# A change to a kernel

A Trainium2 kernel in raw Bass. Each change is traced through the code before it is run; then its result is given, and at the end why.

## The inputs

The reference program's inputs, by name, type and shape:

~~~text
L0_attn_x: float32 [4, 512, 128]
L0_attn_w_q: float32 [128, 128]
L0_attn_w_k: float32 [128, 128]
L0_attn_w_v: float32 [128, 128]
L0_attn_w_o: float32 [128, 128]
L0_ffn_router_w: float32 [8, 128]
L0_ffn_router_b: float32 [8]
L0_ffn_expert_w: float32 [8, 128, 128]
L0_ffn_expert_b: float32 [8, 128]
L0_c: float32 [4, 128]
L0_wmod: float32 [128, 768]
~~~

## The kernel

This version passes the check below.

~~~python
from contextlib import ExitStack
import concourse.bass as bass
from concourse import mybir
F32 = mybir.dt.float32
BF16 = mybir.dt.bfloat16
ALU = mybir.AluOpType
ACT = mybir.ActivationFunctionType
AX_X = mybir.AxisListType.X
B, S, D = 4, 512, 128
H, HD, E = 16, 8, 8
P = 128
NT = S // P
G = 4
UB = H // G
NU = B * UB
TU = G * NT
TILES = NU * TU
PARTS = 3
ROWS = PARTS * PARTS * HD
PAD = 96
MROW = 96
SLOT = 2 * HD
EPS = 1e-5
SUMMED = 2
BANKS = ((0,), (1,), (2, 3))
TB = G * len(BANKS)
TILE_ORDER = (0, 2, 1, 3)
ST_LAG = 26
PV_LAG = ST_LAG + TU + 1
PV_STEPS = 11
def first_query(j):
    return P * min(j, SUMMED)
def place(j, q):
    return (S - P) * j + q
def bank_step(s):
    n, i = divmod(s, NT)
    return n * len(BANKS) + i if i < len(BANKS) and 0 <= n < NU * G else None
def schedule():
    at = {e: {} for e in ("pe", "act", "dve", "pool", "sp")}
    def put(step, batch, part, **stage):
        for engine, name in stage.items():
            for one in ([name] if isinstance(name, str) else name):
                at[engine].setdefault(step, []).append((one, batch, part))
    period = TILES // B
    for b in range(B):
        r = period * (b - 1) + 9 if b else -40
        put(r - 3, b, 0, dve="ln_stats")
        put(r - 2, b, 0, pool="ln_scale")
        put(r, b, 0, act="ln_apply")
        put(r + 3, b, 0, pe="x_turn")
        put(r + 4, b, 0, act="h_make")
        for n, p in enumerate((5, 7, 13, 15)):
            if b:
                put(r + p, b, n, pe="project")
                put(r + p + 1, b, n, dve="rotate")
            else:
                put(r + 5, b, n, pe="project_first", dve="rotate_first")
        cutter = "pool" if b else "dve"
        for x, o in ((0, 9), (1, 17 if b else 9)):
            put(r + o, b, x, **{cutter: "rope_add"})
            put(r + o + 1, b, x, act="part_one")
            put(r + o + 2, b, x, **{cutter: "rest_one"})
            put(r + o + 3, b, x, act="part_two")
            put(r + o + 4, b, x, **{cutter: "part_three"})
            o = o + 7 if b else o + 1
            queue = "sp" if b or x == 0 else "pool"
            for n, name in enumerate(LOADS):
                put(r + o + 2 * n, b, x, **{queue: name})
        v = r + 37 if b else r + 17
        put(v, b, 0, pe="project_v")
        put(v + 1, b, 0, act="v_make")
    put(-42, 0, 0, dve="silu")
    put(-41, 0, 0, dve="modulation")
    put(-38, 0, 0, pe="gate_make")
    put(-36, 0, 1, pe="gate_make")
    for g in range(2):
        put(-20, 0, g, dve="gate")
    for u in range(NU):
        s = TU * (u + 1)
        put(s, u, 0, pool="max_split")
        put(s + 4, u, 0, pe="max_turn")
        put(s + 4, u, 0, act="max_copy")
        put(s + 4, u, 0, sp="max_load")
    for b in range(B):
        e = period * b
        for w in range(2):
            o = e + TU + PV_LAG + PV_STEPS + 2 * TU * w
            put(o, b, w, act="o_copy")
            put(o + 2, b, w, pe="o_turn")
            put(o + 3, b, w, dve="o_norm")
        o += 4
        put(o, b, 0, pe="n_turn")
        put(o + 1, b, 0, act="n_copy")
        put(o + 2, b, 0, pe="out_project")
        put(o + 3, b, 0, dve="residual")
        put(o + 4, b, 1, dve="ln_stats")
        put(o + 5, b, 1, pool="ln_scale")
        put(o + 7, b, 1, act="ln_apply")
        put(o + 12, b, 1, pe="x_turn")
        put(o + 13, b, 1, act="h_make")
        put(o + 14, b, 0, pe="route")
        put(o + 15, b, 0, act="route_copy")
        put(o + 16, b, 0, pe="route_turn")
        put(o + 17, b, 0, dve="logits")
        put(o + 18, b, 0, act="route_exp")
        put(o + 19, b, 0, dve="choose")
        put(o + 22, b, 0, pe="choice_turn")
        put(o + 23, b, 0, act="choice_copy")
        o = e + 2 * period
        for x, p in enumerate((2, 6, 10, 18, 26, 28, 30, 32)):
            put(o + p, b, x, pe="spread")
            put(o + p + 1, b, x, dve="mask")
            if x == 0:
                put(o + p, b, 0, pe="bias")
            else:
                put(o + p, b, x - 1, pe="expert")
        put(o + p + 2, b, E - 1, pe="expert")
        put(o + p + 3, b, 0, dve="finish", sp="store")
    return at
FILLS = ("x_turn", "project", "project_v", "max_turn", "o_turn", "n_turn", "out_project", "route",
         "route_turn", "choice_turn", "spread")
CUTS = ("rope_add", "rest_one", "part_three")
LOADS = ("load_one", "load_two", "load_three")
def fill_numbers(pe_stages):
    n, order = {}, 0
    for step in sorted(pe_stages):
        for stage in pe_stages[step]:
            if stage[0] in FILLS:
                n[stage] = order
                order += 1
    return n
def numbers(stages, name):
    n = {}
    for step in sorted(stages):
        for stage in stages[step]:
            if stage[0] == name:
                n[stage[1:]] = len(n)
    return n
def reuse(act_stages, fill):
    read_by = {"ln_apply": "x_turn", "o_copy": "o_turn"}
    before, free = None, {}
    for step in sorted(act_stages):
        for stage in act_stages[step]:
            if stage[0] in read_by:
                if before:
                    free[stage] = fill[before] + 1
                before = (read_by[stage[0]], *stage[1:])
    return free
def adaln_block(nc, x, cT, wmod, w_qk, w_v, w_o, rope, ident, identb, kpad, w_route, b_route, ranks,
                w_experts, b_experts, out):
    at = schedule()
    fill = fill_numbers(at["pe"])
    ln_no = numbers(at["act"], "ln_apply")
    xn_free = reuse(at["act"], fill)
    first, last = min(min(v) for v in at.values()), max(max(v) for v in at.values())
    steps = range(first, last + 1)
    with ExitStack() as ctx:
        def sb(name, shape, dt=F32):
            return ctx.enter_context(nc.sbuf_tensor(name, shape, dt))
        def psum(name):
            return ctx.enter_context(nc.psum_tensor(name, [P, 512], F32))
        def sem(name):
            return ctx.enter_context(nc.semaphore(name))
        ident_s = sb("ident_s", [P, P])
        identb_s = sb("identb_s", [P, P], BF16)
        rope_s = sb("rope_s", [P, 4, S])
        wqk_s = sb("wqk_s", [P, 4, P])
        wv_s = sb("wv_s", [P, P])
        wog = sb("wog", [P, B, P])
        wr_s = sb("wr_s", [P, 32])
        br_s = sb("br_s", [P, E])
        ranks_s = sb("ranks_s", [P, E])
        we_s = sb("we_s", [P, E, P])
        be_s = sb("be_s", [P, NT * P])
        ones_w = sb("ones_w", [P, 2, 32])
        minus_half = sb("minus_half", [P, NT])
        c_s = sb("c_s", [P, B])
        c_e = sb("c_e", [P, B])
        silu = sb("silu", [P, B])
        modc = sb("modc", [P, 4, B])
        gate = sb("gate", [P, B * D])
        xs = sb("xs", [P, B, NT, D])
        stats = sb("stats", [P, NT, 6])
        mv = sb("mv", [P, NT, 2])
        lnw = sb("lnw", [P, 3, NT])
        xn = sb("xn", [P, NT, D])
        osum = xn[:, :, :].rearrange("p j d -> p (j d)")
        hT = sb("hT", [P, 2, S])
        rot = sb("rot", [P, 2, S])
        qk = sb("qk", [P, S])
        part = sb("part", [P, 2, PARTS, S], BF16)
        qrows = sb("qrows", [P, 2, H * S], BF16)
        krows = sb("krows", [P, 2, H * S], BF16)
        vals = sb("vals", [P, 2, NT, H, 32])
        negmax = sb("negmax", [P, 2, TU])
        mrest = sb("mrest", [P, TU])
        mparts = sb("mparts", [P, 2, PARTS, TU], BF16)
        mturned = sb("mturned", [PARTS * TU, 2, P], BF16)
        probs = sb("probs", [P, 2, G, place(NT - 1, S)])
        wmod_s = probs[:, 1, 0, 0:6 * D]
        wo_s = probs[:, 1, 1, 0:P]
        upper = sb("upper", [P, G, S])
        dsum = sb("dsum", [P, 2, 2, NT, 8])
        den = sb("den", [P, NT, 8])
        rden = sb("rden", [P, NT, 8])
        on = sb("on", [P, NT, 2, 8, HD])
        onT = sb("onT", [P, S])
        gate_a = onT
        lgT = sb("lgT", [P, P])
        choiceT = lgT
        lg = sb("lg", [P, 4, NT, E])
        rsmall = sb("rsmall", [P, 4, NT])
        choice = sb("choice", [P, NT, 32])
        choiceb = sb("choiceb", [P, NT, E], BF16)
        hm = sb("hm", [P, 2, S])
        s_ps = [psum(f"s_ps{i}") for i in range(3)]
        t_ps = [psum(f"t_ps{i}") for i in range(2)]
        o_ps, y_ps, side = psum("o_ps"), psum("y_ps"), psum("side")
        sideb = side[:, :].bitcast(BF16)
        first_banks = (s_ps[0], s_ps[1], s_ps[2], t_ps[1])
        side4 = side[:, :].rearrange("p (j c) -> p j c", j=NT)
        in_x = [sem(f"in_x{b}") for b in range(B)]
        in_c, in_mod, in_ident, in_qk, in_rope, in_v = (
            sem(n) for n in ("in_c", "in_mod", "in_ident", "in_qk", "in_rope", "in_v"))
        in_wo, in_pad, in_moe = sem("in_wo"), sem("in_pad"), sem("in_moe")
        rows_in = [[sem(f"{n}rows_in{i}") for i in range(2)] for n in "qk"]
        first_k_in = sem("first_k_in")
        max_in = [sem(f"max_in{i}") for i in range(2)]
        stored = sem("stored")
        c_exp, silu_done, mod_made, modc_done, gate_done = (
            sem(n) for n in ("c_exp", "silu_done", "mod_made", "modc_done", "gate_done"))
        fixed_set = sem("fixed_set")
        ln_stats_done, ln_scaled, xn_done = sem("ln_stats_done"), sem("ln_scaled"), sem("xn_done")
        side_full, side_read = sem("side_full"), sem("side_read")
        roped, one_done, rest_done, two_done, three_done = (
            sem(n) for n in ("roped", "one_done", "rest_done", "two_done", "three_done"))
        s_full, max_done, max_parts = (sem(n) for n in ("s_full", "max_done", "max_parts"))
        t_full, exp_done, masked, upper_used, pv_done = (
            sem(n) for n in ("t_full", "exp_done", "masked", "upper_used", "pv_done"))
        o_copied = sem("o_copied")
        lg_done, lg_exp, chosen, weighed = (sem(n) for n in ("lg_done", "lg_exp", "chosen", "weighed"))
        first_made = sem("first_made")
        summed, dsum_set = sem("summed"), sem("dsum_set")
        experts_done, y_read, y_done = sem("experts_done"), sem("y_read"), sem("y_done")
        dve_chain, pool_chain = sem("dve_chain"), sem("pool_chain")
        def sums_to(n):
            return n // NT * SUMMED + sum(j < SUMMED for j in TILE_ORDER[:n % NT + 1])
        def unit(n):
            return n // TU, n % TU // NT, TILE_ORDER[n % NT]
        def diagonal(u, g):
            a = probs[:, u % 2, g, 0:P]
            return bass.AP(a.tensor, a.offset, [a.ap[0], [place(1, P) - place(0, 0), NT], [1, P]])
        def load(queue, b, xq, i):
            rows = (qrows, krows)[xq]
            queue.wait_ge((one_done, two_done, three_done)[i], 2 * b + xq + 1)
            if b >= 2:
                queue.wait_ge(t_full, TB * UB * (b - 1))
            for j in range(PARTS):
                r = HD * (PARTS * i + j if xq == 0 else PARTS * j + i)
                queue.dma_start(rows[r:r + HD, b % 2, :], part[:, xq, i, :]).then_inc(loaded(b, xq)[0], 16)
        def loaded(b, x):
            if (b, x) == (0, 1):
                return first_k_in, 16 * PARTS * PARTS
            return rows_in[x][b % 2], 16 * PARTS * PARTS * (b // 2 + (1 if x == 0 or b % 2 else 0))
        def cut_buffers(b, x):
            return (upper[:, 0:2, :], upper[:, 2, :]) if b == 0 and x == 1 else (rot, qk[:, :])
        def cut(engine, name, b, x):
            turned, whole = cut_buffers(b, x)
            if name == "rope_add":
                if b:
                    engine.wait_ge(side_read, fill["project", b, 2 * x + 1] + 1)
                if b:
                    engine.wait_ge(three_done, 2 * b + x)
                engine.tensor_tensor(whole, turned[:, 0, :], turned[:, 1, :], ALU.add).then_inc(roped, 1)
                engine.wait_ge(roped, 2 * b + x + 1)
            if name == "rest_one":
                engine.wait_ge(one_done, 2 * b + x + 1)
                engine.tensor_tensor(whole, whole, part[:, x, 0, :], ALU.subtract).then_inc(rest_done, 1)
                engine.wait_ge(rest_done, 2 * b + x + 1)
            if name == "part_three":
                engine.wait_ge(two_done, 2 * b + x + 1)
                engine.tensor_tensor(part[:, x, 2, :], whole, part[:, x, 1, :],
                                     ALU.subtract).then_inc(three_done, 1)
        block = ctx.enter_context(nc.Block())
        @block.sync
        def _(sp):
            def token_rows(a, b):
                return a[b].rearrange("(j p) d -> p j d", p=P)
            sp.dma_start(xs[:, 0], token_rows(x, 0)).then_inc(in_x[0], 16)
            sp.dma_start(ident_s[:, :], ident).then_inc(in_ident, 16)
            sp.dma_start(identb_s[:, :], identb).then_inc(in_ident, 16)
            sp.dma_start(wqk_s[:, :, :], w_qk).then_inc(in_qk, 16)
            sp.dma_start(rope_s[:, :, :], rope).then_inc(in_rope, 16)
            sp.dma_start(wv_s[:, :], w_v).then_inc(in_v, 16)
            for i in range(2):
                sp.dma_start(qrows[ROWS:PAD, i, :], kpad[0:PAD - ROWS, :]).then_inc(in_pad, 16)
                sp.dma_start(krows[ROWS:MROW + PARTS, i, :], kpad).then_inc(in_pad, 16)
            sp.dma_start(wo_s, w_o).then_inc(in_wo, 16)
            for b in range(1, B):
                sp.dma_start(xs[:, b], token_rows(x, b)).then_inc(in_x[b], 16)
            for dst, src in ((wr_s[:, :], w_route), (br_s[:, :], b_route), (ranks_s[:, :], ranks),
                             (we_s[:, :, :], w_experts), (be_s[:, :], b_experts)):
                sp.dma_start(dst, src).then_inc(in_moe, 16)
            for s in steps:
                for name, b, p in at["sp"].get(s, []):
                    if name in LOADS:
                        load(sp, b, p, LOADS.index(name))
                    if name == "max_load":
                        sp.wait_ge(side_read, fill["max_turn", b, 0] + 1)
                        h = G * (b % UB)
                        sp.dma_start(qrows[MROW:MROW + PARTS, b // UB % 2, h * S:(h + G) * S],
                                     mturned[:, b % 2, :]).then_inc(max_in[b % 2], 16)
                    if name == "store":
                        sp.wait_ge(y_done, b + 1)
                        sp.dma_start(token_rows(out, b), xs[:, b]).then_inc(stored, 16)
            sp.wait_ge(stored, 16 * B)
        @block.tensor
        def _(pe):
            pe.wait_ge(silu_done, 1)
            pe.wait_ge(in_mod, 16)
            for n, j in enumerate((0, 1, 3, 4)):
                mm = pe.matmul(t_ps[0][:, n * B:(n + 1) * B], wmod_s[:, j * D:(j + 1) * D], silu[:, :],
                               start=(n == 0), stop=True, skip_group_check=True)
            mm.then_inc(mod_made, 1)
            def begin(stage):
                if fill[stage]:
                    pe.wait_ge(side_read, fill[stage])
            def turn(src, stage):
                for j in range(NT):
                    mm = pe.transpose(side[:, j * P:(j + 1) * P], src(j), ident_s[:, :])
                mm.then_inc(side_full, 1)
            def side_stage(stage):
                name, b, p = stage
                if name in FILLS:
                    begin(stage)
                if name == "x_turn":
                    pe.wait_ge(in_ident, 32)
                    for j in range(NT):
                        pe.wait_ge(xn_done, NT * ln_no[b, p] + j + 1)
                        mm = pe.transpose(side[:, j * P:(j + 1) * P], xn[:, j, :], ident_s[:, :])
                    mm.then_inc(side_full, 1)
                if name == "gate_make":
                    bank, j = ((o_ps, 2), (y_ps, 5))[p]
                    for i in range(B):
                        mm = pe.matmul(bank[:, i * D:(i + 1) * D], silu[:, i:i + 1].broadcast_to((P, P)),
                                       wmod_s[:, j * D:(j + 1) * D], start=(i == 0), stop=True,
                                       skip_group_check=True)
                    mm.then_inc(mod_made, 1)
                if name == "project_first":
                    pe.wait_ge(in_qk, 16)
                    pe.wait_ge(side_read, fill["x_turn", b, 0] + 1)
                    pe.matmul(first_banks[p][:, :], wqk_s[:, p, :], hT[:, 0, :], start=True,
                              stop=True).then_inc(first_made, 1)
                if name == "project":
                    pe.wait_ge(in_qk, 16)
                    if p == 0:
                        pe.wait_ge(side_read, fill["x_turn", b, 0] + 1)
                    pe.matmul(side[:, :], wqk_s[:, p, :], hT[:, 0, :], start=True, stop=True).then_inc(side_full, 1)
                if name == "project_v":
                    pe.wait_ge(in_v, 16)
                    for j in range(NT):
                        mm = pe.matmul(side[:, j * P:(j + 1) * P], hT[:, 0, j * P:(j + 1) * P], wv_s[:, :],
                                       start=(j == 0), stop=True, skip_group_check=True)
                    mm.then_inc(side_full, 1)
                if name == "max_turn":
                    pe.wait_ge(max_parts, b + 1)
                    pe.transpose(sideb[0:PARTS * TU, 0:P], mparts[:, b % 2].rearrange("p a t -> p (a t)"),
                                 identb_s[:, :]).then_inc(side_full, 1)
                if name == "o_turn":
                    pe.wait_ge(o_copied, 2 * b + p + 1)
                    turn(lambda j: osum[:, j * P:(j + 1) * P], stage)
                if name == "n_turn":
                    pe.wait_ge(side_read, fill["o_turn", b, 1] + 1)
                    turn(lambda j: on[:, j].rearrange("p w g d -> p (w g d)"), stage)
                if name == "out_project":
                    pe.wait_ge(side_read, fill["n_turn", b, 0] + 1)
                    pe.wait_ge(gate_done, 1)
                    for j in range(NT):
                        mm = pe.matmul(side[:, j * P:(j + 1) * P], onT[:, j * P:(j + 1) * P], wog[:, b, :],
                                       start=(j == 0), stop=True, skip_group_check=True)
                    mm.then_inc(side_full, 1)
                if name == "route":
                    pe.wait_ge(side_read, fill["x_turn", b, 1] + 1)
                    pe.wait_ge(in_moe, 80)
                    for j in range(NT):
                        mm = pe.matmul(side[32 * j:32 * j + 32, 0:P], wr_s[:, :], hT[:, 1, j * P:(j + 1) * P],
                                       start=True, stop=True)
                    mm.then_inc(side_full, 1)
                if name == "route_turn":
                    pe.wait_ge(side_read, fill["route", b, 0] + 1)
                    pe.transpose(side[:, 0:P], lgT[:, :], ident_s[:, :]).then_inc(side_full, 1)
                if name == "choice_turn":
                    pe.wait_ge(chosen, 2 * b + 2)
                    pe.transpose(side[:, 0:P], choice[:, :, :].rearrange("p j e -> p (j e)"),
                                 ident_s[:, :]).then_inc(side_full, 1)
                if name == "bias":
                    pe.wait_ge(side_read, fill["choice_turn", b, 0] + 1)
                    pe.wait_ge(gate_done, 2)
                    if b:
                        pe.wait_ge(y_read, b)
                    pe.matmul(y_ps[:, :], choiceT[:, :], be_s[:, :], start=True, stop=False, skip_group_check=True)
                if name == "spread":
                    for j in range(NT):
                        mm = pe.matmul(side[:, j * P:(j + 1) * P], choiceb[:, j, p:p + 1].broadcast_to((P, P)),
                                       identb_s[:, :], start=(j == 0), stop=True, skip_group_check=True)
                    mm.then_inc(side_full, 1)
                if name == "expert":
                    pe.wait_ge(side_read, fill["spread", b, p] + 1)
                    for j in range(NT):
                        mm = pe.matmul(y_ps[:, j * P:(j + 1) * P], hm[:, p % 2, j * P:(j + 1) * P], we_s[:, p, :],
                                       start=False, stop=(p == E - 1), skip_group_check=True)
                    mm.then_inc(experts_done, 1)
            def score(n):
                u, g, j = unit(n)
                b, h = u // UB, G * (u % UB) + g
                if n % (TILES // B) == 0:
                    pe.wait_ge(in_pad, 64)
                    for xq in range(2):
                        pe.wait_ge(*loaded(b, xq))
                if n >= 3:
                    if unit(n - 3)[2] < SUMMED:
                        pe.wait_ge(summed, sums_to(n - 3))
                    else:
                        pe.wait_ge(max_done, n - 2)
                pe.matmul(s_ps[n % 3][:, :], qrows[0:PAD, b % 2, h * S + j * P:h * S + (j + 1) * P],
                          krows[0:PAD, b % 2, h * S:(h + 1) * S], start=True, stop=True).then_inc(s_full, 1)
            def score_turned(n):
                u, g, k = n // TB, n % TB // len(BANKS), n % len(BANKS)
                b, h = u // UB, G * (u % UB) + g
                if n % TB == 0:
                    pe.wait_ge(max_in[u % 2], 16 * (u // 2 + 1))
                if n >= 2:
                    pe.wait_ge(exp_done, n - 1)
                at_col = 0
                for j in BANKS[k]:
                    q = first_query(j)
                    mm = pe.matmul(t_ps[n % 2][:, at_col:at_col + S - q],
                                   krows[0:MROW + PARTS, b % 2, h * S + j * P:h * S + (j + 1) * P],
                                   qrows[0:MROW + PARTS, b % 2, h * S + q:(h + 1) * S],
                                   start=(at_col == 0), stop=True, skip_group_check=True)
                    at_col += S - q
                mm.then_inc(t_full, 1)
            after = [j for j in range(NT) if j * P > first_query(j)]
            kinds = [("upper", 0)] + [("values", j) for j in range(NT)] + [("after", j) for j in after]
            products = {i * (PV_STEPS - 1) // (len(kinds) - 1): kind for i, kind in enumerate(kinds)}
            def value_step(n):
                u, i = n // TU, n % TU
                b, w, r = u // UB, u % UB // 2, u % 2
                if i == 0:
                    pe.wait_ge(masked, G * (u + 1))
                    pe.wait_ge(fixed_set, 1)
                    pe.wait_ge(gate_done, 1)
                    if r == 0 and u >= 2:
                        pe.wait_ge(o_copied, u // 2)
                    if u % UB == 0:
                        pe.wait_ge(side_read, fill["project_v", b, 0] + 1)
                kind, j = products.get(i, (None, 0))
                for g in range(G):
                    rows = slice(32 * g, 32 * g + 32)
                    if kind == "upper":
                        mm = pe.matmul(o_ps[rows, :], ones_w[:, r, :], upper[:, g, :], start=(r == 0), stop=False,
                                       skip_group_check=True)
                        if g == G - 1:
                            mm.then_inc(upper_used, 1)
                    if kind == "after":
                        q = first_query(j)
                        mm = pe.matmul(o_ps[rows, q:j * P], ones_w[:, r, :],
                                       probs[:, u % 2, g, place(j, q):place(j, j * P)],
                                       start=False, stop=False, skip_group_check=True)
                    if kind == "values":
                        mm = pe.matmul(o_ps[rows, j * P:S], vals[:, b % 2, j, 8 * r + 4 * w + g, :],
                                       probs[:, u % 2, g, place(j, j * P):place(j, S)],
                                       start=False, stop=(j == NT - 1), skip_group_check=True)
                if i == max(products):
                    mm.then_inc(pv_done, 1)
            for s in steps:
                if 0 <= s < TILES:
                    score(s)
                n = bank_step(s - ST_LAG)
                if n is not None:
                    score_turned(n)
                if 0 <= s - PV_LAG < TILES:
                    value_step(s - PV_LAG)
                for stage in at["pe"].get(s, []):
                    side_stage(stage)
        @block.scalar
        def _(act):
            act.dma_start(c_s[:, :], cT).then_inc(in_c, 16)
            act.dma_start(wmod_s, wmod).then_inc(in_mod, 16)
            act.wait_ge(in_c, 16)
            act.activation(c_e[:, :], c_s[:, :], ACT.Exp, scale=-1.0).then_inc(c_exp, 1)
            def side_stage(stage):
                name, b, p = stage
                if name == "ln_apply":
                    n = ln_no[b, p]
                    act.wait_ge(ln_scaled, n + 1)
                    if stage in xn_free:
                        act.wait_ge(side_full, xn_free[stage])
                    for j in range(NT):
                        act.activation(xn[:, j, :], xs[:, b, j, :], ACT.Identity, bias=lnw[:, 2, j:j + 1],
                                       scale=lnw[:, 1, j:j + 1]).then_inc(xn_done, 1)
                if name == "h_make":
                    act.wait_ge(modc_done, 1)
                    act.wait_ge(side_full, fill["x_turn", b, p] + 1)
                    act.activation(hT[:, p, :], side[:, :], ACT.Identity, bias=modc[:, 2 * p, b:b + 1],
                                   scale=modc[:, 2 * p + 1, b:b + 1]).then_inc(side_read, 1)
                if name == "part_one":
                    act.wait_ge(roped, 2 * b + p + 1)
                    if b:
                        act.wait_ge(*loaded(b - 1, p))
                    act.copy(part[:, p, 0, :], cut_buffers(b, p)[1]).then_inc(one_done, 1)
                if name == "part_two":
                    act.wait_ge(rest_done, 2 * b + p + 1)
                    act.copy(part[:, p, 1, :], cut_buffers(b, p)[1]).then_inc(two_done, 1)
                if name == "v_make":
                    act.wait_ge(side_full, fill["project_v", b, 0] + 1)
                    act.wait_ge(fixed_set, 1)
                    if b >= 2:
                        act.wait_ge(pv_done, UB * (b - 1))
                    src = side[:, :].rearrange("p (j r h d) -> p j r h d", j=NT, r=2, h=8)
                    for r in range(2):
                        last_op = act.copy(vals[:, b % 2, :, 8 * r:8 * r + 8, SLOT * r:SLOT * r + HD], src[:, :, r])
                    last_op.then_inc(side_read, 1)
                if name == "max_copy":
                    act.wait_ge(side_full, fill["max_turn", b, 0] + 1)
                    if b >= 2:
                        act.wait_ge(max_in[b % 2], 16 * (b // 2))
                    act.copy(mturned[:, b % 2, :], sideb[0:PARTS * TU, 0:P]).then_inc(side_read, 1)
                if name == "o_copy":
                    act.wait_ge(pv_done, UB * b + 2 * p + 2)
                    act.wait_ge(side_full, xn_free[stage])
                    act.copy(osum, o_ps[:, :]).then_inc(o_copied, 1)
                if name == "n_copy":
                    act.wait_ge(side_full, fill["n_turn", b, 0] + 1)
                    act.copy(onT[:, :], side[:, :]).then_inc(side_read, 1)
                if name == "route_copy":
                    act.wait_ge(side_full, fill["route", b, 0] + 1)
                    act.copy(lgT[:, :], side[:, 0:P]).then_inc(side_read, 1)
                if name == "route_exp":
                    act.wait_ge(lg_done, b + 1)
                    act.activation(lg[:, 2], lg[:, 1], ACT.Exp).then_inc(lg_exp, 1)
                if name == "choice_copy":
                    act.wait_ge(side_full, fill["choice_turn", b, 0] + 1)
                    act.copy(choiceT[:, :], side[:, 0:P]).then_inc(side_read, 1)
            def sum_tile(n):
                u, g, j = unit(n)
                act.wait_ge(max_done, n + 1)
                if n == 0:
                    act.wait_ge(dsum_set, 1)
                if u >= 2 * UB and n % TU == 0:
                    act.wait_ge(side_read, fill["o_turn", u // UB - 2, 1] + 1)
                later = s_ps[n % 3][:, (j + 1) * P:S]
                act.activation(later, later, ACT.Exp, bias=negmax[:, u % 2, NT * g + j:NT * g + j + 1],
                               accum_out=dsum[:, u // UB % 2, u % UB // 2, j, 2 * g + u % 2:2 * g + u % 2 + 1]
                               ).then_inc(summed, 1)
            def exponentials(n):
                u, g, k = n // TB, n % TB // len(BANKS), n % len(BANKS)
                act.wait_ge(t_full, n + 1)
                if n == TB:
                    act.wait_ge(gate_done, 1)
                if n % TB == 0 and u >= 2:
                    act.wait_ge(pv_done, u - 1)
                j, tiles = BANKS[k][0], len(BANKS[k])
                width = S - first_query(j)
                a = probs[:, u % 2, g, place(j, first_query(j)):place(j, S)]
                dst = bass.AP(a.tensor, a.offset, [a.ap[0], [place(1, 0), tiles], [1, width]])
                src = t_ps[n % 2][:, 0:width * tiles].rearrange("p (j q) -> p j q", j=tiles)
                act.activation(dst, src, ACT.Exp).then_inc(exp_done, 1)
            for s in steps:
                n = s - 1
                if 0 <= n < TILES and unit(n)[2] < SUMMED:
                    sum_tile(n)
                for stage in at["act"].get(s, []):
                    side_stage(stage)
                n = bank_step(s - ST_LAG)
                if n is not None:
                    exponentials(n)
        @block.vector
        def _(dve):
            chain = [0]
            def link(ins):
                chain[0] += 1
                ins.then_inc(dve_chain, 1)
                dve.wait_ge(dve_chain, chain[0])
            def side_stage(stage):
                name, b, p = stage
                if name == "silu":
                    dve.wait_ge(c_exp, 1)
                    link(dve.tensor_scalar(c_e[:, :], c_e[:, :], 1.0, None, ALU.add))
                    link(dve.reciprocal(c_e[:, :], c_e[:, :]))
                    dve.tensor_tensor(silu[:, :], c_s[:, :], c_e[:, :], ALU.mult).then_inc(silu_done, 1)
                if name == "modulation":
                    dve.wait_ge(mod_made, 1)
                    for n, one in enumerate((0.0, 1.0, 0.0, 1.0)):
                        ins = dve.tensor_scalar(modc[:, n, :], t_ps[0][:, n * B:(n + 1) * B], one, None, ALU.add)
                    ins.then_inc(modc_done, 1)
                if name == "gate":
                    dve.wait_ge(mod_made, p + 2)
                    g, made = ((gate_a, o_ps), (gate, y_ps))[p]
                    link(dve.tensor_scalar(hm[:, p, :], made[:, :], 0.0, 2.0, ALU.is_ge, ALU.mult))
                    link(dve.tensor_scalar(hm[:, p, :], hm[:, p, :], 1.0, None, ALU.subtract))
                    link(dve.tensor_tensor(g[:, :], made[:, :], hm[:, p, :], ALU.mult))
                    ins = dve.scalar_tensor_tensor(g[:, :], g[:, :], 0.25, hm[:, p, :], ALU.max, ALU.mult)
                    if p == 0:
                        link(ins)
                        dve.wait_ge(in_wo, 16)
                        ins = dve.tensor_tensor(wog[:, :, :], gate_a[:, :].rearrange("p (b d) -> p b d", b=B),
                                                wo_s.unsqueeze(1).broadcast_to((P, B, P)), ALU.mult)
                    ins.then_inc(gate_done, 1)
                    dve.wait_ge(gate_done, p + 1)
                if name == "rotate_first":
                    dve.wait_ge(in_rope, 16)
                    dve.wait_ge(first_made, p + 1)
                    link(dve.tensor_tensor(cut_buffers(0, p // 2)[0][:, p % 2, :], first_banks[p][:, :], rope_s[:, p, :], ALU.mult))
                if name in CUTS:
                    cut(dve, name, b, p)
                if name == "ln_stats":
                    n = ln_no[b, p]
                    if p == 0:
                        dve.wait_ge(in_x[b], 16)
                    for j in range(NT):
                        ins = dve.bn_stats(stats[:, j, :], xs[:, b, j, :])
                    link(ins)
                    if n:
                        dve.wait_ge(ln_scaled, n)
                    for j in range(NT):
                        ins = dve.bn_aggr(mv[:, j, :], stats[:, j, :])
                    ins.then_inc(ln_stats_done, 1)
                    dve.wait_ge(ln_stats_done, n + 1)
                if name == "rotate":
                    dve.wait_ge(in_rope, 16)
                    dve.wait_ge(side_full, fill["project", b, p] + 1)
                    if 2 * b + p // 2:
                        dve.wait_ge(roped, 2 * b + p // 2)
                    dve.tensor_tensor(rot[:, p % 2, :], side[:, :], rope_s[:, p, :],
                                      ALU.mult).then_inc(side_read, 1)
                if name == "o_norm":
                    dve.wait_ge(summed, sums_to(TU * (UB * b + 2 * p + 2) - 1))
                    dve.wait_ge(side_full, fill["o_turn", b, p] + 1)
                    v = side[:, :].rearrange("p (j g c) -> p j g c", j=NT, g=8)
                    if b and p == 0:
                        dve.wait_ge(side_full, fill["n_turn", b - 1, 0] + 1)
                    link(dve.tensor_tensor(den[:, :, :], v[:, :, :, HD], dsum[:, b % 2, p], ALU.add))
                    link(dve.reciprocal(rden[:, :, :], den[:, :, :]))
                    dve.tensor_tensor(on[:, :, p], v[:, :, :, 0:HD],
                                      rden[:, :, :].unsqueeze(3).broadcast_to((P, NT, 8, HD)),
                                      ALU.mult).then_inc(side_read, 1)
                if name == "residual":
                    dve.wait_ge(side_full, fill["out_project", b, 0] + 1)
                    dve.tensor_tensor(xs[:, b], side4, xs[:, b], ALU.add).then_inc(side_read, 1)
                    dve.wait_ge(side_read, fill["out_project", b, 0] + 1)
                if name == "logits":
                    dve.wait_ge(side_full, fill["route_turn", b, 0] + 1)
                    if b:
                        dve.wait_ge(lg_exp, b)
                    turned = side[:, 0:P].rearrange("p (j e) -> p j e", j=NT)
                    dve.tensor_tensor(lg[:, 0], turned[:, :, 0:E], br_s[:, :].unsqueeze(1).broadcast_to((P, NT, E)),
                                      ALU.add).then_inc(side_read, 1)
                    dve.wait_ge(side_read, fill["route_turn", b, 0] + 1)
                    link(dve.tensor_reduce(rsmall[:, 0, :], lg[:, 0], AX_X, ALU.max))
                    dve.tensor_tensor(lg[:, 1], lg[:, 0], rsmall[:, 0, :].unsqueeze(2).broadcast_to((P, NT, E)),
                                      ALU.subtract).then_inc(lg_done, 1)
                if name == "choose":
                    dve.wait_ge(lg_done, b + 1)
                    link(dve.tensor_scalar(lg[:, 3], lg[:, 1], 0.0, None, ALU.is_ge))
                    link(dve.tensor_tensor(lg[:, 3], lg[:, 3], ranks_s[:, :].unsqueeze(1).broadcast_to((P, NT, E)),
                                           ALU.mult))
                    link(dve.tensor_reduce(rsmall[:, 1, :], lg[:, 3], AX_X, ALU.min))
                    if b:
                        dve.wait_ge(experts_done, E * b)
                    dve.tensor_tensor(choice[:, :, 0:E], lg[:, 3],
                                      rsmall[:, 1, :].unsqueeze(2).broadcast_to((P, NT, E)),
                                      ALU.is_equal).then_inc(chosen, 1)
                    dve.wait_ge(chosen, 2 * b + 1)
                    dve.tensor_copy(choiceb[:, :, :], choice[:, :, 0:E]).then_inc(chosen, 1)
                    dve.wait_ge(lg_exp, b + 1)
                    link(dve.tensor_reduce(rsmall[:, 2, :], lg[:, 2], AX_X, ALU.add))
                    link(dve.reciprocal(rsmall[:, 3, :], rsmall[:, 2, :]))
                if name == "mask":
                    dve.wait_ge(side_full, fill["spread", b, p] + 1)
                    if E * b + p >= 2:
                        dve.wait_ge(experts_done, E * b + p - 1)
                    dve.tensor_tensor(hm[:, p % 2, :], side[:, :], hT[:, 1, :], ALU.mult).then_inc(side_read, 1)
                if name == "finish":
                    dve.wait_ge(experts_done, E * (b + 1))
                    for j in range(NT):
                        ins = dve.scalar_tensor_tensor(hm[:, 0, j * P:(j + 1) * P], y_ps[:, j * P:(j + 1) * P],
                                                       rsmall[:, 3, j:j + 1], gate[:, b * D:(b + 1) * D],
                                                       ALU.mult, ALU.mult)
                    ins.then_inc(y_read, 1)
                    dve.wait_ge(y_read, b + 1)
                    dve.tensor_tensor(xs[:, b], hm[:, 0, :].rearrange("p (j d) -> p j d", j=NT), xs[:, b],
                                      ALU.add).then_inc(y_done, 1)
            def maximum(n):
                u, g, j = unit(n)
                i = NT * g + j
                dve.wait_ge(s_full, n + 1)
                if n % TU == 0 and u >= 2:
                    dve.wait_ge(max_parts, u - 1)
                dve.tensor_reduce(negmax[:, u % 2, i:i + 1], s_ps[n % 3][:, :], AX_X, ALU.max,
                                  negate=True).then_inc(max_done, 1)
            dve.memset(dsum[:, :, :, :, :], 0.0).then_inc(dsum_set, 1)
            link(dve.memset(choice[:, :, :], 0.0))
            for s in steps:
                for stage in at["dve"].get(s, []):
                    side_stage(stage)
                if 0 <= s < TILES:
                    maximum(s)
        @block.gpsimd
        def _(pool):
            chain = [0]
            def link(ins):
                chain[0] += 1
                ins.then_inc(pool_chain, 1)
                pool.wait_ge(pool_chain, chain[0])
            def fixed():
                link(pool.memset(minus_half[:, :], -0.5))
            def fixed_values():
                pool.memset(ones_w[:, :, :], 0.0)
                link(pool.memset(vals[:, :, :, :, :], 0.0))
                for r in range(2):
                    at_ones = slice(SLOT * r + HD, SLOT * r + 2 * HD)
                    pool.memset(ones_w[:, r, at_ones], 1.0)
                    for i in range(2):
                        ins = pool.memset(vals[:, i, :, 8 * r:8 * r + 8, at_ones], 1.0)
                ins.then_inc(fixed_set, 1)
            def side_stage(stage):
                name, b, p = stage
                if name == "ln_scale":
                    n = ln_no[b, p]
                    pool.wait_ge(ln_stats_done, n + 1)
                    if n:
                        pool.wait_ge(xn_done, NT * n)
                    link(pool.tensor_scalar(lnw[:, 0, :], mv[:, :, 1], EPS, 1.0, ALU.add, ALU.mult))
                    link(pool.tensor_tensor(lnw[:, 1, :], lnw[:, 0, :], minus_half[:, :], ALU.pow))
                    link(pool.tensor_tensor(lnw[:, 2, :], mv[:, :, 0], lnw[:, 1, :], ALU.mult))
                    pool.tensor_scalar(lnw[:, 2, :], lnw[:, 2, :], -1.0, 0.0, ALU.mult, ALU.add).then_inc(ln_scaled, 1)
                if name in CUTS:
                    cut(pool, name, b, p)
                if name in LOADS:
                    load(pool, b, p, LOADS.index(name))
                if name == "max_split":
                    m = mparts[:, b % 2]
                    pool.wait_ge(max_done, TU * (b + 1))
                    if b >= 2:
                        pool.wait_ge(side_full, fill["max_turn", b - 2, 0] + 1)
                    link(pool.tensor_scalar(m[:, 0, :], negmax[:, b % 2, :], 1.0, 0.0, ALU.mult, ALU.add))
                    link(pool.tensor_tensor(mrest[:, :], negmax[:, b % 2, :], m[:, 0, :], ALU.subtract))
                    link(pool.tensor_scalar(m[:, 1, :], mrest[:, :], 1.0, 0.0, ALU.mult, ALU.add))
                    pool.tensor_tensor(m[:, 2, :], mrest[:, :], m[:, 1, :], ALU.subtract).then_inc(max_parts, 1)
            def mask(u, g):
                pool.wait_ge(exp_done, TB * u + len(BANKS) * (g + 1))
                if u and g == 0:
                    pool.wait_ge(upper_used, u)
                d = diagonal(u, g)
                link(pool.affine_select(out=upper[:, g, :].rearrange("p (j q) -> p j q", j=NT), in_=d,
                                        compare_op=ALU.is_ge, fill=0.0, base=-1, pattern=[[0, NT], [-1, P]],
                                        channel_multiplier=1))
                pool.affine_select(out=d, in_=d, compare_op=ALU.is_ge, fill=0.0, base=0,
                                   pattern=[[0, NT], [1, P]], channel_multiplier=-1).then_inc(masked, 1)
            fixed()
            fixed_values()
            for s in steps:
                n = s - ST_LAG
                if 0 <= n < TILES and n % NT == NT - 1:
                    mask(n // TU, n % TU // NT)
                for stage in at["pool"].get(s, []):
                    side_stage(stage)
def kernel(L0_attn_x, L0_attn_w_q, L0_attn_w_k, L0_attn_w_v, L0_attn_w_o, L0_ffn_router_w, L0_ffn_router_b,
           L0_ffn_expert_w, L0_ffn_expert_b, L0_c, L0_wmod):
    import numpy as np
    import concourse.bacc as bacc
    from concourse.bass_utils import run_bass_kernel_spmd
    bf16 = mybir.dt.np(mybir.dt.bfloat16)
    def by_dim(w, swap):
        t = np.asarray(w).reshape(H, HD, D).transpose(2, 1, 0)
        return (t[:, [1, 0, 3, 2, 5, 4, 7, 6]] if swap else t).reshape(D, D)
    w_qk = np.stack([by_dim(L0_attn_w_q, 0), by_dim(L0_attn_w_q, 1), by_dim(L0_attn_w_k, 0),
                     by_dim(L0_attn_w_k, 1)], axis=1)
    w_v = np.asarray(L0_attn_w_v).reshape(2, 2, G, HD, D).transpose(4, 1, 0, 2, 3).reshape(D, D)
    w_o = np.asarray(L0_attn_w_o).T.reshape(2, 2, G, HD, D).transpose(0, 2, 1, 3, 4).reshape(D, D)
    w_route = np.zeros((D, 32), np.float32)
    w_route[:, :E] = np.asarray(L0_ffn_router_w).T
    b_experts = np.zeros((NT, 32, NT, D), np.float32)
    for j in range(NT):
        b_experts[j, :E, j] = np.asarray(L0_ffn_expert_b)
    half = np.arange(HD // 2, dtype=np.float32)
    freq = np.float32(10000.0) ** (-(half * np.float32(2.0) / np.float32(HD)))
    angle = (np.arange(S, dtype=np.float32)[:, None] * freq[None, :]).astype(np.float32)
    cos, sin = np.cos(angle).astype(np.float32), np.sin(angle).astype(np.float32)
    rope = np.zeros((HD, H, 4, S), np.float32)
    for d in range(HD):
        signed = sin[:, d // 2] if d % 2 else -sin[:, d // 2]
        for n, table in enumerate((cos[:, d // 2], signed)):
            rope[d, :, n] = table / np.sqrt(np.float32(HD))
            rope[d, :, 2 + n] = table
    kpad = np.zeros((MROW + PARTS - ROWS, H * S), bf16)
    kpad[MROW - ROWS:] = 1
    arrays = {
        "x": L0_attn_x, "cT": np.asarray(L0_c).T, "wmod": L0_wmod, "w_qk": w_qk, "w_v": w_v, "w_o": w_o,
        "rope": rope.reshape(P, 4, S), "ident": np.eye(P, dtype=np.float32), "identb": np.eye(P).astype(bf16),
        "kpad": kpad, "w_route": w_route,
        "b_route": np.broadcast_to(np.asarray(L0_ffn_router_b), (P, E)),
        "ranks": np.broadcast_to(np.arange(E, dtype=np.float32) - E, (P, E)),
        "w_experts": np.asarray(L0_ffn_expert_w).transpose(2, 0, 1),
        "b_experts": b_experts.reshape(P, NT * D),
    }
    nc = bacc.Bacc("TRN2", target_bir_lowering=False, num_devices=1)
    held, args = {}, []
    for name, a in arrays.items():
        a = np.ascontiguousarray(a)
        held[f"in_{name}"] = a
        args.append(nc.dram_tensor(f"in_{name}", a.shape, mybir.dt.from_np(a.dtype), kind="ExternalInput").ap())
    args.append(nc.dram_tensor("out_0", (B, S, D), F32, kind="ExternalOutput").ap())
    adaln_block(nc, *args)
    r = run_bass_kernel_spmd(nc, [held], core_ids=[0])
    return r.results[0]["out_0"]
~~~

## The check

Each version is built for the chip and then run in the instruction-level simulator with its race detector on. The run must end, and the outputs must be finite and agree with the reference within bounds. A version can fail by a data race, a semaphore race, a deadlock, NaN or inf, wrong values, a read of memory that it has not written, or a refusal by the build. The simulator fills memory that was never written with NaN and refuses most reads of bytes that still belong to an earlier tile.

## Change 1, to the kernel above

~~~diff
--- before.py
+++ after.py
@@ -54,18 +54,17 @@
                 put(r + p, b, n, pe="project")
                 put(r + p + 1, b, n, dve="rotate")
             else:
-                put(r + 5, b, n, pe="project_first", dve="rotate_first")
+                put(r + 5 + 2 * n, b, n, pe="project_first", dve="rotate_first")
         cutter = "pool" if b else "dve"
-        for x, o in ((0, 9), (1, 17 if b else 9)):
+        for x, o in ((0, 9), (1, 17 if b else 10)):
             put(r + o, b, x, **{cutter: "rope_add"})
             put(r + o + 1, b, x, act="part_one")
             put(r + o + 2, b, x, **{cutter: "rest_one"})
             put(r + o + 3, b, x, act="part_two")
             put(r + o + 4, b, x, **{cutter: "part_three"})
             o = o + 7 if b else o + 1
-            queue = "sp" if b or x == 0 else "pool"
             for n, name in enumerate(LOADS):
-                put(r + o + 2 * n, b, x, **{queue: name})
+                put(r + o + 2 * n, b, x, **{"pool" if (b, x) == (0, 1) and n < 2 else "sp": name})
         v = r + 37 if b else r + 17
         put(v, b, 0, pe="project_v")
         put(v + 1, b, 0, act="v_make")
@@ -224,7 +223,7 @@
             sem(n) for n in ("in_c", "in_mod", "in_ident", "in_qk", "in_rope", "in_v"))
         in_wo, in_pad, in_moe = sem("in_wo"), sem("in_pad"), sem("in_moe")
         rows_in = [[sem(f"{n}rows_in{i}") for i in range(2)] for n in "qk"]
-        first_k_in = sem("first_k_in")
+        early_k_in = sem("early_k_in")
         max_in = [sem(f"max_in{i}") for i in range(2)]
         stored = sem("stored")
         c_exp, silu_done, mod_made, modc_done, gate_done = (
@@ -257,11 +256,14 @@
                 queue.wait_ge(t_full, TB * UB * (b - 1))
             for j in range(PARTS):
                 r = HD * (PARTS * i + j if xq == 0 else PARTS * j + i)
-                queue.dma_start(rows[r:r + HD, b % 2, :], part[:, xq, i, :]).then_inc(loaded(b, xq)[0], 16)
+                queue.dma_start(rows[r:r + HD, b % 2, :], part[:, xq, i, :]).then_inc(
+                    early_k_in if (b, xq) == (0, 1) and i < 2 else rows_in[xq][b % 2], 16)
         def loaded(b, x):
-            if (b, x) == (0, 1):
-                return first_k_in, 16 * PARTS * PARTS
-            return rows_in[x][b % 2], 16 * PARTS * PARTS * (b // 2 + (1 if x == 0 or b % 2 else 0))
+            n = 16 * PARTS * PARTS * (b // 2 + 1)
+            if x == 0 or b % 2:
+                return [(rows_in[x][b % 2], n)]
+            early = 16 * PARTS * 2
+            return [(rows_in[x][0], n - early), (early_k_in, early)]
         def cut_buffers(b, x):
             return (upper[:, 0:2, :], upper[:, 2, :]) if b == 0 and x == 1 else (rot, qk[:, :])
         def cut(engine, name, b, x):
@@ -416,7 +418,8 @@
                 if n % (TILES // B) == 0:
                     pe.wait_ge(in_pad, 64)
                     for xq in range(2):
-                        pe.wait_ge(*loaded(b, xq))
+                        for semaphore, value in loaded(b, xq):
+                            pe.wait_ge(semaphore, value)
                 if n >= 3:
                     if unit(n - 3)[2] < SUMMED:
                         pe.wait_ge(summed, sums_to(n - 3))
@@ -507,7 +510,8 @@
                 if name == "part_one":
                     act.wait_ge(roped, 2 * b + p + 1)
                     if b:
-                        act.wait_ge(*loaded(b - 1, p))
+                        for semaphore, value in loaded(b - 1, p):
+                            act.wait_ge(semaphore, value)
                     act.copy(part[:, p, 0, :], cut_buffers(b, p)[1]).then_inc(one_done, 1)
                 if name == "part_two":
                     act.wait_ge(rest_done, 2 * b + p + 1)
~~~

### Trace

1. The hunks, in the diff's order.
   - Schedule, batch 0: `project_first`/`rotate_first` move from step `r + 5` to `r + 5 + 2 * n`. They touch `first_banks`, `rot`, `upper[:, 0:2, :]`, `first_made`, `dve_chain`.
   - Schedule, cuts: the key side (x = 1) of batch 0 starts at offset 10 instead of 9. This touches `upper`, `part`, `roped`, `one_done`, `rest_done`, `two_done`, `three_done`.
   - Schedule, loads: for (0, 1), `load_one` and `load_two` stay on the pool queue and `load_three` goes to sp.
   - Semaphore `first_k_in` becomes `early_k_in`.
   - `load` picks `early_k_in` or `rows_in[xq][b % 2]` per part.
   - `loaded` returns a list of pairs, with new totals.
   - `score` and `part_one` loop over that list.

2. New step numbers for batch 0. `r = -40`. The loop `for n, p in enumerate((5, 7, 13, 15))` uses n in the else branch, so `project_first`/`rotate_first` 0, 1, 2, 3 fall at -35, -33, -31, -29. The cutter is dve for b = 0. Query side, o = 9: `rope_add` -31, `part_one` -30, `rest_one` -29, `part_two` -28, `part_three` -27. Key side, o = 10: `rope_add` -30, `part_one` -29, `rest_one` -28, `part_two` -27, `part_three` -26. Loads: query at -30, -28, -26 on sp; key at -29, -27 on pool and -25 on sp.

3. Does `project_first` still find its operands and banks? `x_turn` is at -37 and `h_make` at -36, and the wait `pe.wait_ge(side_read, fill["x_turn", b, 0] + 1)` holds. The banks are `s_ps[0..2]` and `t_ps[1]`, one each, and the first score is at step 0. `gate_make` at -38 and -36 uses `o_ps` and `y_ps`. `first_made` climbs 1 to 4 in PE order and `rotate_first` p waits for p + 1. This closes.

4. Does each `rope_add` on dve come after the two rotations it adds? The writer is `link(dve.tensor_tensor(cut_buffers(0, p // 2)[0][:, p % 2, :], first_banks[p][:, :], rope_s[:, p, :], ALU.mult))`. Rotations 0 and 1 fill `rot[:, 0]` and `rot[:, 1]`. Rotations 2 and 3 fill `upper[:, 0, :]` and `upper[:, 1, :]`, because `cut_buffers(0, 1)` gives `(upper[:, 0:2, :], upper[:, 2, :])`.
   The reader is `engine.tensor_tensor(whole, turned[:, 0, :], turned[:, 1, :], ALU.add)`.
   Query side: rotations at -35 and -33, addition at -31. Each rotation is linked, so both have completed. Closed.
   Key side: rotation 2 is at -31, the addition at -30, rotation 3 at -29. The dve block issues `for s in steps: for stage in at["dve"].get(s, [])`, so -30 comes before -29. The key addition is issued before rotation 3 exists on that queue.

5. Could some wait hold that addition until rotation 3? For b = 0 both `if b:` waits in `rope_add` are skipped, and nothing there names `first_made`. A wait could not help anyway: the writer stands later on the same in-order Vector queue. The Trainium skill's tensor engine page gives VectorE a strict FIFO queue. So the operand `turned[:, 1, :]` is `upper[:, 1, :]` as it was at that moment.

6. Has anything written `upper[:, 1, :]` earlier? The other writer of `upper[:, 1, :]` is `affine_select(out=upper[:, g, :]...)` in `mask`, which runs at step 29 at the earliest (`n = s - ST_LAG`, n % 4 == 3). The initial memsets cover `dsum`, `choice`, `minus_half`, `ones_w` and `vals`. No DMA targets `upper`. So P by 512 floats are read that were never written, on every schedule. In the earlier version all four rotations stood at -35 and both additions at -31, which is the order that the stagger breaks.

7. Where does it go? The sum goes into `upper[:, 2, :]`; `part_one` at -29 copies it to `part[:, 1, 0, :]`, and the loads put it in `krows`. The fill value is NaN, so every batch 0 key becomes NaN if the run goes on. Rotation 3 then writes `upper[:, 1, :]` at -29, after the addition has completed (`engine.wait_ge(roped, 2 * b + x + 1)`, value 2), so the two accesses are ordered and no race is reported for this pair.

8. Does anything stop the run before -30? On dve: `ln_stats` at -43, `silu` -42, `modulation` -41, then rotations at -35, -33, -31. `rope_add` 0 at -31 waits `roped` >= 1, its own increment. Within step -31 rotation 2 was put before `rope_add` 0, so it runs first. `rotate_first` needs `in_rope` and `first_made`, both supplied. No cycle before the bad addition.

9. Cut counters. `part_one` of (0, 0) at -30 and (0, 1) at -29 raise `one_done` to 1 and 2; `rest_one` at -29 and -28 waits for 1 and 2. `part_two` at -28 and -27 raises `two_done` to 1 and 2; `part_three` at -27 and -26 raises `three_done` to 1 and 2. On act no `part_two` stands before the `part_one` it needs. Interleaving the two sides causes no deadlock: `roped` is 1 by step -31 and 2 by step -30.

10. Load routing. sp issues query `load_three` at -26 (`three_done` >= 1) and key `load_three` at -25 (`three_done` >= 2). Pool issues key `load_one` at -29 and `load_two` at -27. All of it stands before `max_load`. Destination rows differ between cuts: `r = HD * (PARTS * j + i)`. Closed.

11. Totals. (0, 1): early has 2 cuts x 3 DMAs x 16 = 96; `rows_in[1][0]` gets 48. `loaded(0, 1)` has n = 144 and returns (rows_in[1][0], 48) and (early_k_in, 96). For (2, 1): n = 288, minus 96 is 192 = 48 + 144. (1, 1) and (3, 1) give 144 and 288 on `rows_in[1][1]`; query sides give 144 and 288 per buffer. All agree. The DMA page of the Trainium skill warns that DMAs sharing a semaphore can fill each other's partial counts; here each wait is for the full total of everything issued until then, and batch 2 loads stand behind `queue.wait_ge(t_full, TB * UB * (b - 1))`, after the batch 0 scores. Closed.

12. Names and callers. `first_k_in` is gone from every printed use; both callers of `loaded` loop over pairs, and `load` no longer indexes its result. The build has no fault from this.

13. Weighing. The semaphore changes close. The one fault is certain: the key `rope_add` of batch 0 at step -30 reads `upper[:, 1, :]`, whose only earlier-phase writer, rotation 3, stands at -29 on the same queue. The forecast is a read of never-written memory, met first at that addition; NaN in the scores is its consequence, and the nearest alternative label if the simulator reports the value rather than the read.

Verdict before the run: it reads memory that it has not written, or goes out of bounds (chance of passing: 2 in 100).

### Result

The version read memory that it had not written, or went out of bounds.

~~~text
RuntimeError: Attempt to read data for sbuf tensor upper (id: 41) accessed memory that's uninitialized
~~~

## Trying a fix

Steps 4 to 6 found it: the uninitialized tensor `upper` in the message is the key `rope_add`'s operand `upper[:, 1, :]`, read at -30, before rotation 3 at -29. The addition must follow that rotation; offset 11 supplies this and keeps the stagger.

~~~diff
--- before.py
+++ after.py
@@ -57,5 +57,5 @@
                 put(r + 5 + 2 * n, b, n, pe="project_first", dve="rotate_first")
         cutter = "pool" if b else "dve"
-        for x, o in ((0, 9), (1, 17 if b else 10)):
+        for x, o in ((0, 9), (1, 17 if b else 11)):
             put(r + o, b, x, **{cutter: "rope_add"})
             put(r + o + 1, b, x, act="part_one")
~~~

At -29 `put` lists rotation 3, then the query `rest_one`, then the key `rope_add`; the linked rotation completes before the addition. Key stages end with `part_three` at -25, and the last key load falls at -24, before score 0. The interleaved cuts on Vector and Scalar wait only on earlier stages. The remaining risk is the split of `early_k_in` and `rows_in`, which the first failure hid; its totals of 96, 48 and 192 agree, so a pass is likely. Chance of passing: 91 in 100.

The patched version passed the check.

The run confirms that the key addition, issued after rotation 3, no longer reads unwritten memory; the patched version was not run on a chip. The patch cures the fault by order on the Vector queue, with the wait in `link` between rotation 3 and the addition. The stagger, the load routing and the split semaphores all stay; only the key cut's start at offset 10 is given up. The split passed along with the patch. Moving rotation 3 to step -30 would be another place, since `put` lists rotations before cuts.

## Why change 1 failed

The rule comes from the code, with the Trainium skill's strict FIFO for VectorE: a producer issued later on one queue cannot feed an earlier read. Before the change the schedule's order, with the wait in `link` after each rotation, protected the additions, since batch 0 skips the `if b:` waits in `rope_add`. A chip would be harmed: the sum would take leftover SBUF bytes in place of the second rotary term, giving wrong batch 0 keys.

The trace in hindsight. The forecast was right. Steps 4, 5 and 6 decided it, and they hold. The result settles that the read itself is refused, which step 13 had left open against a NaN label.

The failing run stopped there, so it does not test the semaphore split of step 11; the patched version keeps that split and passes the check.

To carry over. When the steps of a staged schedule are staggered, recompute for each consumer the step of the last producer it reads, and compare their issue order where they share an engine, above all where first-batch branches skip the waits. The read also needs a wait for the producer's completion, which `link` gives here.
